# A change to a kernel

A Trainium2 kernel in raw Bass. Each change is traced through the code before it is run; then its result is given, and at the end why.

## The inputs

From the reference program:

~~~python
kernel_name = 'mk_recurrent_d1_jaxref_r8_0bddac'
_drawn_inputs = setup_inputs
def setup_inputs(seed: int=0):
    np.random.seed(seed)
    _w = jnp.asarray
    def _L0_attn_setup():
        import jax, jax.numpy as jnp
        import numpy as np
        DIM = 256
        HEADS = 32
        WINDOW = 8
        B = 4
        N = 197
        def _local_mask(w, n):
            i = jnp.arange(n)[:, None]
            j = jnp.arange(n)[None, :]
            d = jnp.abs(i - j).astype(jnp.float32)
            in_win = (j >= i - w) & (j < i + w)
            return jnp.where(in_win, (w - d / 2.0) / w, 0.0)
        key = jax.random.key(seed)
        k1, k2, k3, k4 = jax.random.split(key, 4)
        x = jax.random.normal(k1, (B, N, DIM), dtype=jnp.float32)
        qkv_w = jax.random.normal(k2, (3 * DIM, DIM), dtype=jnp.float32) * 0.02
        proj_w = jax.random.normal(k3, (DIM, DIM), dtype=jnp.float32) * 0.02
        proj_b = jax.random.normal(k4, (DIM,), dtype=jnp.float32) * 0.02
        return {'x': x, 'qkv_w': qkv_w, 'proj_w': proj_w, 'proj_b': proj_b}
    _L0_attn_in = _L0_attn_setup()
    def _L0_ffn_setup():
        import jax, jax.numpy as jnp
        import numpy as np
        SEQ, BS, D, F, E = (128, 2, 256, 256, 8)
        key = jax.random.key(seed)
        ks = jax.random.split(key, 8)
        s = 0.02
        return {'hidden_states': jax.random.normal(ks[0], (SEQ, BS, D), jnp.float32), 'router_w': jax.random.normal(ks[1], (D, E), jnp.float32) * s, 'gate_w': jax.random.normal(ks[2], (E, D, F), jnp.float32) * s, 'up_w': jax.random.normal(ks[3], (E, D, F), jnp.float32) * s, 'down_w': jax.random.normal(ks[4], (E, F, D), jnp.float32) * s, 'shared_gate_w': jax.random.normal(ks[5], (D, F), jnp.float32) * s, 'shared_up_w': jax.random.normal(ks[6], (D, F), jnp.float32) * s, 'shared_down_w': jax.random.normal(ks[7], (F, D), jnp.float32) * s}
    _L0_ffn_in = _L0_ffn_setup()
    _d = {'L0_attn_x': _L0_attn_in['x'], 'L0_attn_qkv_w': _L0_attn_in['qkv_w'], 'L0_attn_proj_w': _L0_attn_in['proj_w'], 'L0_attn_proj_b': _L0_attn_in['proj_b'], 'L0_ffn_router_w': _L0_ffn_in['router_w'], 'L0_ffn_gate_w': _L0_ffn_in['gate_w'], 'L0_ffn_up_w': _L0_ffn_in['up_w'], 'L0_ffn_down_w': _L0_ffn_in['down_w'], 'L0_ffn_shared_gate_w': _L0_ffn_in['shared_gate_w'], 'L0_ffn_shared_up_w': _L0_ffn_in['shared_up_w'], 'L0_ffn_shared_down_w': _L0_ffn_in['shared_down_w']}
    _x0 = _d['L0_attn_x']
    _d['L0_attn_x'] = jax.random.normal(jax.random.fold_in(jax.random.key(seed), 1), (8, 512, 256), dtype=_x0.dtype)
    del _x0
    return _d
def setup_inputs(seed=0):
    import zlib
    import numpy as np
    out = dict(_drawn_inputs(seed))
    spreads = {}
    factors = {'L0_attn_qkv_w': 8.0,
     'L0_attn_proj_w': 8.0,
     'L0_attn_proj_b': 8.0,
     'L0_ffn_router_w': 8.0,
     'L0_ffn_gate_w': 8.0,
     'L0_ffn_up_w': 8.0,
     'L0_ffn_down_w': 8.0,
     'L0_ffn_shared_gate_w': 8.0,
     'L0_ffn_shared_up_w': 8.0,
     'L0_ffn_shared_down_w': 8.0}
    for name, (base, spread) in spreads.items():
        noise = np.random.default_rng([zlib.crc32(name.encode()), seed]).standard_normal(out[name].shape)
        drawn = base * np.exp(spread * noise) if base else spread * noise
        out[name] = jnp.asarray(drawn.astype(out[name].dtype))
    for name, factor in factors.items():
        out[name] = (out[name] * factor).astype(out[name].dtype)
    return out
~~~

## The kernel

This version passes the check below. Parts that the changes do not touch are left out, as marked.

~~~python
from contextlib import ExitStack
import numpy as np
import concourse.bass as bass
from concourse import mybir
F32 = mybir.dt.float32
BF16 = mybir.dt.bfloat16
I32 = mybir.dt.int32
U32 = mybir.dt.uint32
ALU = mybir.AluOpType
ACT = mybir.ActivationFunctionType
AX = mybir.AxisListType.X
P = 128
BATCH, SEQ, C = 8, 512, 256
H, HD = 32, 8
WIN = 8
NTOK = BATCH * SEQ
T = NTOK // P
KC = C // P
E, F = 8, 256
NT = T + E
EPS = 1e-5
NEG = -3e38
QB = 32
KW = QB + 2 * WIN - 1
KP = 64
HS = 4
G = H // HS
U = NTOK // (2 * QB)
UB = SEQ // (2 * QB)
HALF = 256
KH = HALF + 2 * WIN
NH = NTOK // HALF
UH = HALF // (2 * QB)
PADW = WIN + SEQ + 24
# ... lines 35 to 46 stand in the diff
C_STAY = C_BIAS + C
C_TRI, C_ONE = C_STAY, C_STAY + P
# ... lines 49 to 51 left out
C_END = C_MASK + 3 * KW
# ... lines 53 to 60 left out
    at = np.arange(KW)[None, :] - (np.arange(P) % QB)[:, None]
# ... lines 62 to 71 left out
    at = block % (SEQ // QB)
    return 1 if at == 0 else 2 if at == SEQ // QB - 1 else 0
def key_pieces(n):
    found = []
    for i in range(2):
        block = block_of(n, i)
        first = block // (SEQ // QB) * SEQ
        lo, hi = block * QB - WIN, block * QB - WIN + KW
        for t in range(T):
            a, b = max(lo, t * P, first), min(hi, t * P + P, first + SEQ)
            if a < b:
                found.append((i, i * KP + a - lo, t, a - t * P, b - a))
    return found
# ... lines 85 to 114 stand in the diff
          const, out, xs_dram, ys_dram):
    ctx = ExitStack()
    with ctx:
        def sb(name, shape, dt=F32):
            return ctx.enter_context(nc.sbuf_tensor(name, shape, dt))
        def sem(name):
            return ctx.enter_context(nc.semaphore(name))
        X = sb("X", [P, T, C])
        xnT = sb("xnT", [P, BATCH, KC, PADW])
        SH0 = sb("SH0", [P, 4, C])
        qc = sb("qc", [P, KC, HALF])
        kc = sb("kc", [P, KC, KH])
        qBD = [sb(f"qBD{i}", [P, KC, HALF // QB, HS, QB]) for i in range(2)]
        kBD = [sb(f"kBD{i}", [P, KC, HS, KH]) for i in range(2)]
# ... lines 129 to 131 left out
        VB = [sb(f"VB{i}", [P, 2, C]) for i in range(2)]
        O = sb("O", [P, KC, 2, HS, HD])
        OT = [sb(f"OT{i}", [P, KC * 2, 2, QB]) for i in range(2)]
# ... lines 135 to 140 left out
        wsdn = sb("wsdn", [P, KC, C])
        wrt = sb("wrt", [P, KC, E])
# ... lines 143 to 155 stand in the diff
        identb = sb("identb", [P, P], BF16)
        maskb = sb("maskb", [P, 3, G, KW], BF16)
# ... lines 158 to 162 left out
        mv = sb("mv", [P, 8, T])
        stats = sb("stats", [P, T, 6])
        rt = EB[:, 0:4 * T * E].rearrange("p (k c) -> p k c", k=4)
        at = 4 * T * E
        lg = EB[:, at:at + T * E].rearrange("p (t e) -> p t e", e=E)
# ... lines 168 to 171 left out
        Y = [EB[:, i * CT * C:(i + 1) * CT * C] for i in range(3)]
        XR = [EB[:, (3 + i) * CT * C:(4 + i) * CT * C] for i in range(3)]
        ident = cst[:, C_ID:C_ID + P]
        mw = cst[:, C_M:C_M + KW]
        bias = cst[:, C_BIAS:C_BIAS + C]
        tri = rcst[:, C_TRI - C_STAY:C_TRI - C_STAY + P]
        ones = rcst[:, C_ONE - C_STAY:C_ONE - C_STAY + P]
        maskf = rcst[:, C_MASK - C_STAY:].rearrange("p (m k) -> p m k", m=3)
        psS = ctx.enter_context(nc.psum_tensor("psS", [P, 2, 512], F32))
# ... lines 181 to 188 stand in the diff
            return rows[:, k:k + CT, :]
        s_x = [sem(f"s_x{i}") for i in range(len(GROUPS))]
# ... lines 191 to 197 stand in the diff
        m_full = [sem(f"m_full{i}") for i in range(2)]
        a_qk, a_S, a_mul, a_max, a_sub, a_exp, a_T, a_PT, a_V, a_PV, a_sum, a_rec, a_nrm, a_OT, a_s = (
# ... lines 200 to 212 stand in the diff
        def freed(eng, job):
            kind, i = job
            if kind in ("q", "k0", "k1"):
# ... lines 216 to 221 stand in the diff
                eng.wait_ge(a_V, i + 1)
            elif kind == "xb":
                eng.wait_ge(b_hT, i + 1)
            elif kind == "sg":
                eng.wait_ge(f_ag, 2 * (i // UB) + i % UB // 2 + 1)
            elif kind == "su":
                eng.wait_ge(f_hT, 2 * (i // UB) + i % UB // 2 + 1)
            elif kind == "sd":
                eng.wait_ge(f_sh, 2 * (i // UB) + i % UB - 3)
            elif kind == "xc":
# ... lines 232 to 239 stand in the diff
            for i, (lo, hi) in enumerate(GROUPS):
                sp.dma_start(X[:, lo:hi, :], x_tiles[:, lo:hi, :]).then_inc(s_x[i], 16)
# ... lines 242 to 282 stand in the diff
                return sp.value_load(etabi[0:1, i:i + 1], min_val=0, max_val=E - 1)
            def load_weights(i):
                e = expert(i)
                if i >= 2:
                    full(sp, ("xb", i - 2))
                for w, c0 in ((gate_w, 0), (up_w, F)):
                    sp.dma_start(egu[:, i % 2, :, c0:c0 + F],
# ... lines 290 to 299 stand in the diff
                sp.dma_start(stage[:, i % 4, :], xs_dram[i * P:(i + 1) * P, :]).then_inc(b_in[i % 4], 16)
            def load_x(c):
                b = c % 3
                if c == 0:
                    full(sp, ("xc", NT - 1))
                if c >= 3:
                    sp.wait_ge(d_st[b], 16 * (c // 3))
                sp.dma_start(XR[b].rearrange("p (t c) -> p t c", t=CT), x_tiles[:, c * CT:(c + 1) * CT, :]).then_inc(d_x[b], 16)
            def store(c):
                b = c % 3
# ... lines 310 to 363 stand in the diff
            def scatter(t):
                pool.wait_ge(r_row, t + 1)
                pool.indirect_dma_start(xs_dram, bass.IndirectOffsetOnAxis(ap=slot[:, t:t + 1], axis=0),
                                        X[:, t, :], None).then_inc(r_scat[t // (T // SENDS)], 16)
            def subtract(n):
                pool.wait_ge(a_max, n + 1)
                s = Sx[n % 3][:, :, 0:KW]
                nc.gpsimd.tensor_tensor(s, s, mx[n % 3][:, :].unsqueeze(2).broadcast_to([P, 2 * G, KW]),
                                        ALU.subtract).then_inc(a_sub, 1)
            def gather(c):
                b = c % 3
                if c == 0:
# ... lines 376 to 398 stand in the diff
        def _(act):
# ... lines 400 to 411 stand in the diff
                    if h >= 1:
                        act.wait_ge(x_q[(h - 1) % 2], 256 * ((h - 1) // 2 + 1))
# ... lines 414 to 420 stand in the diff
                s = Sx[n % 3][:, :, 0:KW]
# ... lines 422 to 443 left out
            def x_out(i):
                ps = full(act, ("xa", i))
                if i >= 2:
                    full(act, ("xb", i - 2))
                copy(xT[:, i % 2, :, :], ps[:, 0:C].rearrange("p (k c) -> p k c", k=KC)).then_inc(b_xT, 1)
            def gate_out(i):
                ps = full(act, ("xb", i))
                if i >= 1:
                    act.wait_ge(b_ea, i)
                nc.scalar.activation(et[:, :], ps[:, 0:F], ACT.Tanh, scale=0.5).then_inc(b_et, 1)
            def y_out(i):
                ps = full(act, ("xc", i))
                if i >= 3:
                    act.wait_ge(b_st[i % 3], 16 * (i // 3))
# ... lines 458 to 506 stand in the diff
            copy, reduce = nc.vector.tensor_copy, nc.vector.tensor_reduce
# ... lines 508 to 512 left out
            def moments(i):
                dve.wait_ge(s_x[i], 16)
# ... lines 515 to 522 stand in the diff
                tt(m(3), me, mo, ALU.subtract)
                step(tt(m(4), m2e, m2o, ALU.add))
                ts(m(0), m(0), 0.5, None, ALU.mult)
                step(tt(m(3), m(3), m(3), ALU.mult))
                step(ts(m(4), m(4), 1.0 / C, EPS, ALU.mult, ALU.add))
                step(ts(m(3), m(3), 0.25, None, ALU.mult))
# ... lines 529 to 563 stand in the diff
                first = rcst[:, C_FIRST - C_STAY:C_FIRST - C_STAY + E].unsqueeze(1).broadcast_to([P, T, E])
                step(tt(v3(0), v3(0), first, ALU.mult))
                step(reduce(mv[:, 3, :], v3(0), AX, ALU.max))
                tt(v3(1), first, mv[:, 3, :].unsqueeze(2).broadcast_to([P, T, E]), ALU.is_equal).then_inc(r_oh, 1)
            def score():
                dve.wait_ge(r_tanh, 1)
                ts(mv[:, 7, :], mv[:, 5, :], 0.5, 0.5, ALU.mult, ALU.add).then_inc(r_sce, 1)
# ... lines 571 to 594 left out
            def table():
# ... lines 596 to 598 left out
                step(ts(etabs[:, :], etabs[:, :], float(E - 1), None, ALU.min))
                copy(etabi[:, :], etabs[:, :]).then_inc(r_tab, 1)
# ... lines 601 to 607 stand in the diff
                tt(s, psS[:, :, 0:BW].rearrange("p i (g k) -> p i g k", k=KW),
                   mw.unsqueeze(1).unsqueeze(1).broadcast_to([P, 2, G, KW]), ALU.mult).then_inc(a_mul, 1)
            def largest(n):
                dve.wait_ge(a_mul, n + 1)
# ... lines 612 to 625 stand in the diff
                reduce(sm[:, :], Sx[n % 3][:, :, 0:KW], AX, ALU.add).then_inc(a_sum, 1)
                dve.wait_ge(a_sum, n + 1)
                nc.vector.reciprocal(rs[n % 2][:, :, :, :], sm[:, :].rearrange("p (j r i) -> p j i r", j=KC, r=HS)).then_inc(a_rec, 1)
            def divide(n):
                dve.wait_ge(a_PV, n + 1)
                dve.wait_ge(a_rec, n + 1)
                v = psV[:, :, 0:8 * VC].rearrange("p j (k c) -> p j k c", c=VC)
                inverse = rs[n % 2][:, :, :, :].rearrange("p j i r -> p j (i r)")
                o = O[:, :, :, :, :].rearrange("p j i r d -> p j (i r) d")
                for h in range(HS):
                    rows = slice(QB * h, QB * h + QB)
                    last = tt(o[rows], v[rows, :, :, HD * h:HD * h + HD],
# ... lines 638 to 645 left out
            def shared(kind, n):
# ... lines 647 to 651 left out
                else:
                    dve.wait_ge(f_ag, 2 * b + c + 1)
                    if b >= 1 and c == 0:
                        full(dve, ("sd", (b - 1) * UB + 5))
# ... lines 656 to 709 stand in the diff
            def bank(job):
                if JOB[job] >= 2:
                    freed(pe, ORDER[JOB[job] - 2])
                return psM[JOB[job] % 2]
# ... lines 714 to 739 stand in the diff
                            last = mm(ps[:, j * HALF:(j + 1) * HALF], wqkv[:, kc, j * P:(j + 1) * P],
                                      xnT[:, b, kc, WIN + at:WIN + at + HALF], start=kc == 0, stop=kc == KC - 1)
                else:
                    j = int(kind[1])
                    for kc in range(KC):
                        last = mm(ps[:, 0:KH], wqkv[:, kc, C + j * P:C + (j + 1) * P],
                                  xnT[:, b, kc, at:at + KH], start=kc == 0, stop=kc == KC - 1)
                posted(last, (kind, h))
            def scores(n):
# ... lines 749 to 760 stand in the diff
                    mm(psS[:, i, 0:BW], identb[:, :], maskb[:, mask_kind(block), :, :].rearrange("p g k -> p (g k)"),
                       start=True, stop=False)
                    for j in range(KC):
                        last = mm(psS[:, i, j * HS * KW:(j + 1) * HS * KW], qBD[h % 2][:, j, k, :, :].rearrange("p s q -> p (s q)"),
# ... lines 765 to 774 left out
            def values(t):
                ps = bank(("v", t))
                at = WIN + t % 4 * P
                for kc in range(KC):
                    last = mm(ps[:, 0:C], xnT[:, t // 4, kc, at:at + P], wqkv[:, kc, 2 * C:3 * C], start=kc == 0, stop=kc == KC - 1)
                posted(last, ("v", t))
# ... lines 781 to 788 stand in the diff
                    rows = psV[:, g // HS, 0:8 * VC].rearrange("p (i r c) -> p i r c", i=2, c=VC)
                    last = mm(rows[:, :, g % HS, :], PTs[n % 2][:, g, :], VB[n % 2][:, :, g * VC:(g + 1) * VC], start=True, stop=True)
                last.then_inc(a_PV, 1)
# ... lines 792 to 821 left out
            def expert_rows(i):
                ps = bank(("xa", i))
                pe.wait_ge(b_in[i % 4], 16 * (i // 4 + 1))
                for kc in range(KC):
                    last = flip(ps[:, kc * P:(kc + 1) * P], stage[:, i % 4, kc * P:(kc + 1) * P], ident)
                posted(last, ("xa", i))
            def expert_up(i):
                ps = bank(("xb", i))
                pe.wait_ge(b_xT, i + 1)
                pe.wait_ge(b_wg[i % 2], 32 * (i // 2 + 1))
                for f in range(2 * F // P):
                    for kc in range(KC):
                        last = mm(ps[:, f * P:(f + 1) * P], egu[:, i % 2, kc, f * P:(f + 1) * P], xT[:, i % 2, kc, :],
                                  start=kc == 0, stop=kc == KC - 1)
                posted(last, ("xb", i))
# ... lines 837 to 884 stand in the diff
        "L0_ffn_up_w", "L0_ffn_down_w", "L0_ffn_shared_gate_w", "L0_ffn_shared_up_w", "L0_ffn_shared_down_w"]
# ... lines 886 to 893 left out
def kernel(**inputs):
# ... lines 895 to 899 left out
    for name in _INS:
        a = _np.ascontiguousarray(laid_out(name, _np.asarray(inputs[name])))
        arrays["in_" + name] = a
        args.append(nc.dram_tensor("in_" + name, a.shape, F32, kind="ExternalInput").ap())
    arrays["const"] = constants(_np.asarray(inputs["L0_attn_proj_b"]))
    args.append(nc.dram_tensor("const", (P, C_END), F32, kind="ExternalInput").ap())
    args.append(nc.dram_tensor("out_0", (BATCH * SEQ, C), F32, kind="ExternalOutput").ap())
    for name, shape in (("xs_dram", (NT * P, C)), ("ys_dram", (NT * P, C))):
        args.append(nc.dram_tensor(name, shape, F32, kind="Internal").ap())
# ... lines 909 to 911 left out
~~~

## The check

Each version is built for the chip and then run in the instruction-level simulator with its race detector on. The run must end, and the outputs must be finite and agree with the reference within bounds. A version can fail by a data race, a semaphore race, a deadlock, NaN or inf, wrong values, a read of memory that it has not written, or a refusal by the build. The simulator fills memory that was never written with NaN and refuses most reads of bytes that still belong to an earlier tile.

## Change 1, to the kernel above

~~~diff
--- before.py
+++ after.py
@@ -35,12 +35,19 @@
 VC = HS * HD
 BW = G * KW
 GROUPS = ((0, 4), (4, 12), (12, 20), (20, 28), (28, 32))
+BT = SEQ // P
+LN = ((0, BT), (BT, T))
 SENDS = 4
-E0 = 13
+ROUTE = BATCH
+SENT = ROUTE + 2
+SPS = 5
+E0 = SENT + 8
+NP = NT // 2
+EARLY = 4
 CT = 2
 NC = T // CT
-LAST = U + 4
-C_STEP = E0 + NT + 2
+LAST = U + 3
+C_STEP = E0 + NP + 2
 C_ID = 0
 C_M = C_ID + P
 C_BIAS = C_M + KW
@@ -85,30 +92,38 @@
 PIECES = [len(key_pieces(n)) for n in range(U)]
 def spread(n):
     return 16 * sum(PIECES[n % 2:n + 1:2])
+def pair_at(n, lag):
+    p = n - E0 - lag
+    return (2 * p, 2 * p + 1) if 0 <= p < NP else ()
 def jobs_of(n):
+    if n == -1:
+        return [("tp", 0), ("tp", 1), ("q", 0), ("k0", 0), ("k1", 0)]
     found = []
-    if n < 0:
-        if n == -1:
-            found = [("q", 0), ("k0", 0), ("k1", 0)]
-        return found
     h = n // UH + 1
-    if h < NH and n % UH < 3:
-        found.append((("q", "k0", "k1")[n % UH], h))
-    if n == 0:
+    if h < NH and n % UH == 0:
+        found += [("q", h), ("k0", h)]
+    if h < NH and n % UH == 1:
+        found.append(("k1", h))
+    if 1 <= n < BATCH:
+        found += [("tp", 2 * n), ("tp", 2 * n + 1)]
+    if n == ROUTE:
         found.append(("cnt", 0))
-    if 0 <= n - E0 < NT:
-        found.append(("xa", n - E0))
+    found += [("xc", i) for i in pair_at(n, 2)]
     if n == 0 or (n % 2 and n // 2 + 1 < T):
         found.append(("v", (n + 1) // 2))
-    if 0 <= n - 1 - E0 < NT:
-        found.append(("xb", n - 1 - E0))
+    found += [("xb", i) for i in pair_at(n, 1)]
     if n < U and n % UB < 6:
         found.append((("sg", "su", "sg", "su", "sd", "sd")[n % UB], n))
-    if 0 <= n - 2 - E0 < NT:
-        found.append(("xc", n - 2 - E0))
+    found += [("xa", i) for i in pair_at(n, 0)]
+    if n < BATCH:
+        found.append(("lg", n))
     if n >= 5 and n % 2 == 1 and (n - 5) // 2 < T:
         found.append(("pr", (n - 5) // 2))
     return found
+def silu_at(n):
+    return [c for c in range(NC) if max(C_STEP + 1 + c, 2 * BT * (c // 2) + 5 + c % 2) == n]
+def result_at(n):
+    return [c for c in range(NC) if max(C_STEP + 2 + c, 4 * c + 7) == n]
 ORDER = [job for n in range(-1, LAST + 1) for job in jobs_of(n)]
 JOB = {job: k for k, job in enumerate(ORDER)}
 def build(nc, x, wqkv_d, wproj_d, router_w, gate_w, up_w, down_w, sgate_w, sup_w, sdown_w,
@@ -143,13 +158,15 @@
         tg = sb("tg", [P, SEQ])
         ag = sb("ag", [P, SEQ])
         hTs = sb("hTs", [P, KC, SEQ])
-        EB = sb("EB", [P, 2 * KC * 2 * F + 3 * KC * C])
+        EB = sb("EB", [P, 2 * KC * 2 * F + 2 * KC * C])
+        S0 = sb("S0", [P, EARLY, C])
+        blank = sb("blank", [P, C])
         egu = EB[:, 0:2 * KC * 2 * F].rearrange("p (b k f) -> p b k f", b=2, k=KC)
-        edn = EB[:, 2 * KC * 2 * F:].rearrange("p (b k c) -> p b k c", b=3, k=KC)
+        edn = EB[:, 2 * KC * 2 * F:].rearrange("p (b k c) -> p b k c", b=2, k=KC)
         stage = sb("stage", [P, 4, C])
         xT = sb("xT", [P, 2, KC, P])
         et = sb("et", [P, F])
-        ea = sb("ea", [P, F])
+        ea = sb("ea", [P, 2, F])
         ehT = sb("ehT", [P, 2, KC, P])
         yb = sb("yb", [P, 3, C])
         cst = sb("cst", [P, C_STAY])
@@ -181,8 +198,6 @@
         psT = ctx.enter_context(nc.psum_tensor("psT", [P, 2, 512], F32))
         psV = ctx.enter_context(nc.psum_tensor("psV", [P, 2, 512], F32))
         psM = [ctx.enter_context(nc.psum_tensor(f"psM{i}", [P, 512], F32)) for i in range(2)]
-        psN = [psS[:, 0, :], psS[:, 1, :], psT[:, 0, :], psT[:, 1, :]]
-        psL = psV[:, 0, :]
         def shared_rows(t):
             b, k = divmod(t, SEQ // P)
             rows = SH0 if b == 0 else xnT[:, b - 1].rearrange("p k c -> p (k c)")[:, 0:4 * C].rearrange("p (t c) -> p t c", c=C)
@@ -191,7 +206,7 @@
         s_const, s_wq, s_ws, s_wr, s_fill, s_zero, s_cast = (
             sem("s_" + n) for n in ("const", "wq", "ws", "wr", "fill", "zero", "cast"))
         s_dve, s_bn, s_var, s_sqrt = (sem("s_" + n) for n in ("dve", "bn", "var", "sqrt"))
-        n_xn, n_tr, n_xT, n_lg, n_lgc = (sem("n_" + n) for n in ("xn", "tr", "xT", "lg", "lgc"))
+        n_xn, n_xT, n_lgc = (sem("n_" + n) for n in ("xn", "xT", "lgc"))
         r_sc, r_tanh, r_sce, r_oh, r_cnt, r_slot, r_row, r_tab = (
             sem("r_" + n) for n in ("sc", "tanh", "sce", "oh", "cnt", "slot", "row", "tab"))
         r_scat = [sem(f"r_scat{i}") for i in range(SENDS)]
@@ -200,13 +215,15 @@
             sem("a_" + n) for n in ("qk", "S", "mul", "max", "sub", "exp", "T", "PT", "V", "PV", "sum", "rec", "nrm", "OT", "s"))
         x_q, x_k, x_v = ([sem(f"x_{n}{i}") for i in range(2)] for n in ("q", "k", "v"))
         f_tg, f_ag, f_hT, f_sh = (sem("f_" + n) for n in ("tg", "ag", "hT", "sh"))
-        b_in, b_wd, b_st = ([sem(f"b_{n}{i}") for i in range(k)] for n, k in (("in", 4), ("wd", 3), ("st", 3)))
+        b_in, b_wd, b_st = ([sem(f"b_{n}{i}") for i in range(k)] for n, k in (("in", 4), ("wd", 2), ("st", 3)))
         b_wg = [sem(f"b_wg{i}") for i in range(2)]
         b_xT, b_et, b_ea, b_hT, b_y = (sem("b_" + n) for n in ("xT", "et", "ea", "hT", "y"))
         d_y, d_x, d_st = ([sem(f"d_{n}{i}") for i in range(3)] for n in ("y", "x", "st"))
         d_z, d_t, d_w, d_g, d_o = (sem("d_" + n) for n in ("z", "t", "w", "g", "o"))
         x_tiles = x.rearrange("(t p) c -> p t c", p=P)
         out_v = out.rearrange("(t p) c -> p t c", p=P)
+        def attended(t):
+            return S0[:, t:t + 1, :] if t < EARLY else X[:, t:t + 1, :]
         def full(eng, job):
             eng.wait_ge(m_full[JOB[job] % 2], JOB[job] // 2 + 1)
             return psM[JOB[job] % 2]
@@ -216,6 +233,10 @@
                 eng.wait_ge(a_qk, 3 * i + ("q", "k0", "k1").index(kind) + 1)
             elif kind == "cnt":
                 eng.wait_ge(r_cnt, 1)
+            elif kind == "tp":
+                eng.wait_ge(n_xT, i + 1)
+            elif kind == "lg":
+                eng.wait_ge(n_lgc, i + 1)
             elif kind == "xa":
                 eng.wait_ge(b_xT, i + 1)
             elif kind == "v":
@@ -232,8 +253,6 @@
                 eng.wait_ge(b_y, i + 1)
             else:
                 eng.wait_ge(a_s, i + 1)
-        def combine_at(n):
-            return [c for c in range(NC) if max(C_STEP + c * 3 // 4, 7 + 2 * CT * c) == n]
         block = ctx.enter_context(nc.Block())
         @block.sync
         def _(sp):
@@ -242,41 +261,35 @@
                 if i == 0:
                     sp.dma_start(cst[:, :], const[:, 0:C_STAY]).then_inc(s_const, 16)
                     sp.dma_start(rcst[:, :], const[:, C_STAY:C_END]).then_inc(s_const, 16)
-                if i == 1:
-                    sp.dma_start(wrt[:, :, :], router_w.rearrange("(k p) f -> p k f", p=P)).then_inc(s_wr, 16)
                     sp.dma_start(wqkv[:, :, :], wqkv_d.rearrange("(k p) f -> p k f", p=P)).then_inc(s_wq, 16)
             for dst, src in ((wsgu[:, :, 0:F], sgate_w), (wsgu[:, :, F:2 * F], sup_w), (wsdn[:, :, :], sdown_w)):
                 sp.dma_start(dst, src.rearrange("(k p) f -> p k f", p=P)).then_inc(s_ws, 16)
+            sp.dma_start(wrt[:, :, :], router_w.rearrange("(k p) f -> p k f", p=P)).then_inc(s_wr, 16)
             sp.dma_start(wp[:, :, :], wproj_d).then_inc(s_ws, 16)
-            sp.wait_ge(s_zero, 1)
-            for i in range(NT // 4):
+            sp.wait_ge(s_zero, 2)
+            def fill(i):
                 sp.dma_start(xs_dram[i * 4 * P:(i + 1) * 4 * P, :].rearrange("(p r) c -> p r c", r=4),
-                             qBD[1][:, 0, :, :, :].rearrange("p b s q -> p (b s q)").rearrange("p (r c) -> p r c", r=4)).then_inc(s_fill, 16)
-            sp.wait_ge(s_zero, 3)
+                             blank[:, :].unsqueeze(1).broadcast_to([P, 4, C])).then_inc(s_fill, 16)
             def spread_q(h):
                 sp.wait_ge(a_qk, 3 * h + 1)
                 if h >= 2:
                     sp.wait_ge(a_S, UH * (h - 1))
-                if h == 1:
-                    sp.wait_ge(s_fill, 16 * (NT // 4))
                 for r in range(HS):
                     for s in range(HS):
                         p0 = 32 * r + 8 * s
                         sp.dma_start(qBD[h % 2][p0:p0 + 8, :, :, s, :],
                                      qc[p0:p0 + 8, :, :].rearrange("p k (b q) -> p k b q", q=QB)).then_inc(x_q[h % 2], 16)
-            def spread_k(h):
-                sp.wait_ge(a_qk, 3 * h + 3)
+            def spread_k(h, j):
+                sp.wait_ge(a_qk, 3 * h + 2 + j)
                 if h >= 2:
                     sp.wait_ge(a_S, UH * (h - 1))
                 for r in range(HS):
                     p0 = 32 * r
-                    sp.dma_start(kBD[h % 2][p0:p0 + 32, :, r, :], kc[p0:p0 + 32, :, :]).then_inc(x_k[h % 2], 16)
+                    sp.dma_start(kBD[h % 2][p0:p0 + 32, j, r, :], kc[p0:p0 + 32, j, :]).then_inc(x_k[h % 2], 16)
             def spread_v(n):
                 sp.wait_ge(a_V, 1 + max(t for _, _, t, _, _ in key_pieces(n)))
                 if n >= 2:
                     sp.wait_ge(a_PV, n - 1)
-                else:
-                    sp.wait_ge(s_zero, 3)
                 for i, key, t, row, k in key_pieces(n):
                     sp.dma_start(VB[n % 2][key:key + k, i, :], vS[row:row + k, t % 3, :]).then_inc(x_v[n % 2], 16)
             def expert(i):
@@ -290,10 +303,10 @@
                                  w[bass.ds(e, 1)].rearrange("e (k p) f -> p (e k) f", p=P)).then_inc(b_wg[i % 2], 16)
             def load_down(i):
                 e = expert(i)
-                if i >= 3:
-                    full(sp, ("xc", i - 3))
-                sp.dma_start(edn[:, i % 3, :, :],
-                             down_w[bass.ds(e, 1)].rearrange("e (k p) c -> p (e k) c", p=P)).then_inc(b_wd[i % 3], 16)
+                if i >= 2:
+                    full(sp, ("xc", i - 2))
+                sp.dma_start(edn[:, i % 2, :, :],
+                             down_w[bass.ds(e, 1)].rearrange("e (k p) c -> p (e k) c", p=P)).then_inc(b_wd[i % 2], 16)
             def load_rows(i):
                 if i >= 4:
                     full(sp, ("xa", i - 4))
@@ -310,54 +323,59 @@
                 sp.wait_ge(d_o, c + 1)
                 sp.dma_start(out_v[:, c * CT:(c + 1) * CT, :], XR[b].rearrange("p (t c) -> p t c", t=CT)).then_inc(d_st[b], 16)
             spread_q(0)
-            spread_k(0)
+            spread_k(0, 0)
+            spread_k(0, 1)
             for n in range(LAST + 1):
                 h = n // UH + 1
                 if h < NH and n % UH == 1:
                     spread_q(h)
-                if h < NH and n % UH == 3:
-                    spread_k(h)
-                e = n - E0
-                if e == -2:
+                    spread_k(h, 0)
+                if h < NH and n % UH == 2:
+                    spread_k(h, 1)
+                for c in result_at(n - 1):
+                    store(c)
+                    if c + 3 < NC:
+                        load_x(c + 3)
+                if 0 <= n - 1 < U:
+                    spread_v(n - 1)
+                for i in range(2 * n - 4, 2 * n - 2):
+                    if 0 <= i < NT // 4:
+                        fill(i)
+                if n == E0 - 1:
                     for k in range(SENDS):
                         sp.wait_ge(r_scat[k], 16 * (T // SENDS))
                     sp.wait_ge(r_tab, 1)
                     sp.wait_ge(s_cast, 2)
-                    load_weights(0)
-                    load_down(0)
-                    for i in range(3):
+                    for i in range(2):
                         load_rows(i)
-                if 1 <= e + 1 < NT:
-                    load_weights(e + 1)
-                if 0 <= n - 1 < U:
-                    spread_v(n - 1)
-                if 1 <= e + 1 < NT:
-                    load_down(e + 1)
-                if 3 <= e + 3 < NT:
-                    load_rows(e + 3)
-                if n == C_STEP - 1:
+                for i in pair_at(n + 1, 0):
+                    if i >= 2:
+                        load_rows(i)
+                for i in pair_at(n, 1):
+                    load_down(i)
+                for i in pair_at(n, 0):
+                    load_weights(i)
+                if n == C_STEP:
                     for c in range(3):
                         load_x(c)
-                for c in combine_at(n):
-                    store(c)
-                    if c + 3 < NC:
-                        load_x(c + 3)
+            for c in result_at(LAST):
+                store(c)
             for b in range(3):
                 sp.wait_ge(d_st[b], 16 * len(range(b, NC, 3)))
         @block.gpsimd
         def _(pool):
             zero = nc.gpsimd.memset
-            zero(qBD[1][:, :, :, :, :], 0.0).then_inc(s_zero, 1)
+            zero(blank[:, :], 0.0)
             zero(xnT[:, :, :, 0:WIN], 0.0)
             zero(xnT[:, :, :, WIN + SEQ:PADW], 0.0).then_inc(s_zero, 1)
-            zero(qBD[0][:, :, :, :, :], 0.0)
-            for k in kBD:
-                zero(k[:, :, :, :], 0.0)
+            for i in range(2):
+                zero(qBD[i][:, :, :, :, :], 0.0)
+                zero(kBD[i][:, :, :, :], 0.0)
+            for v in VB:
+                zero(v[:, :, :], 0.0)
             for s in Sx:
-                zero(s[:, :, :], 0.0)
-            for v in VB:
-                blank = zero(v[:, :, :], 0.0)
-            blank.then_inc(s_zero, 1)
+                cleared = zero(s[:, :, :], 0.0)
+            cleared.then_inc(s_zero, 1)
             pool.wait_ge(s_const, 16 * 2)
             nc.gpsimd.tensor_copy(identb[:, :], ident).then_inc(s_cast, 1)
             nc.gpsimd.tensor_copy(maskb[:, :, :, :], maskf.unsqueeze(2).broadcast_to([P, 3, G, KW])).then_inc(s_cast, 1)
@@ -376,23 +394,32 @@
                     for k in range(3):
                         pool.wait_ge(b_st[k], 16 * len(range(k, NT, 3)))
                 if c >= 3:
-                    pool.wait_ge(d_o, c - 2)
+                    pool.wait_ge(d_w, c - 2)
                 for k in range(CT):
                     t = c * CT + k
                     pool.indirect_dma_start(Y[b][:, k * C:(k + 1) * C], None, ys_dram,
                                             bass.IndirectOffsetOnAxis(ap=slot[:, t:t + 1], axis=0)).then_inc(d_y[b], 16)
-            subtract(0)
-            pool.wait_ge(s_fill, 16 * (NT // 4))
-            pool.wait_ge(r_slot, 1)
-            for n in range(1, LAST + 1):
-                for t in range((n - 1) * 4, min(n * 4, T)):
-                    scatter(t)
+            def combine(c):
+                b = c % 3
+                z = shared_rows(c * CT).rearrange("p t c -> p (t c)")
+                pool.wait_ge(d_y[b], 16 * CT * (c // 3 + 1))
+                pool.wait_ge(f_sh, c + 1)
+                nc.gpsimd.tensor_tensor(z, Y[b], z, ALU.add).then_inc(d_z, 1)
+            for n in range(LAST + 1):
                 if n < U:
                     subtract(n)
-                if n == C_STEP - 1:
+                for c in silu_at(n):
+                    combine(c)
+                if n == SENT:
+                    pool.wait_ge(s_fill, 16 * (NT // 4))
+                    pool.wait_ge(r_slot, 1)
+                for t in range((n - SENT) * SPS, min((n - SENT + 1) * SPS, T)):
+                    if t >= 0:
+                        scatter(t)
+                if n == C_STEP:
                     for c in range(3):
                         gather(c)
-                for c in combine_at(n):
+                for c in silu_at(n - 1):
                     if c + 3 < NC:
                         gather(c + 3)
         @block.scalar
@@ -400,12 +427,12 @@
             def copy(dst, src):
                 return nc.scalar.activation(dst, src, ACT.Copy)
             def rows_of(k):
-                act.wait_ge(n_tr, k + 1)
+                ps = full(act, ("tp", k))
                 if k == 0:
-                    act.wait_ge(s_zero, 2)
-                b, t = divmod(2 * k, SEQ // P)
+                    act.wait_ge(s_zero, 1)
+                b, t = divmod(2 * k, BT)
                 at = WIN + t * P
-                copy(xnT[:, b, :, at:at + 2 * P], psN[k % 4].rearrange("p (k c) -> p k c", k=KC)).then_inc(n_xT, 1)
+                copy(xnT[:, b, :, at:at + 2 * P], ps[:, :].rearrange("p (k c) -> p k c", k=KC)).then_inc(n_xT, 1)
             def qk_out(kind, h):
                 ps = full(act, (kind, h))
                 if kind == "q":
@@ -414,7 +441,7 @@
                     copy(qc[:, :, :], ps[:, :].rearrange("p (k c) -> p k c", k=KC)).then_inc(a_qk, 1)
                 else:
                     if h >= 1:
-                        act.wait_ge(x_k[(h - 1) % 2], 64 * ((h - 1) // 2 + 1))
+                        act.wait_ge(x_k[(h - 1) % 2], 128 * ((h - 1) // 2 + 1))
                     copy(kc[:, int(kind[1]), :], ps[:, 0:KH]).then_inc(a_qk, 1)
             def exps(n):
                 act.wait_ge(a_sub, n + 1)
@@ -458,49 +485,56 @@
                 copy(yb[:, i % 3, :], ps[:, 0:C]).then_inc(b_y, 1)
                 act.wait_ge(b_y, i + 1)
                 act.dma_start(ys_dram[i * P:(i + 1) * P, :], yb[:, i % 3, :]).then_inc(b_st[i % 3], 16)
-            def outer(c):
+            def silu(c):
                 act.wait_ge(d_z, c + 1)
                 z = shared_rows(c * CT).rearrange("p t c -> p (t c)")
                 nc.scalar.activation(Y[c % 3], z, ACT.Tanh, scale=0.5).then_inc(d_t, 1)
-            for i, (lo, hi) in enumerate(GROUPS):
+            def deviation(i):
+                lo, hi = LN[i]
                 act.wait_ge(s_var, i + 1)
                 nc.scalar.activation(mv[:, 2, lo:hi], mv[:, 1, lo:hi], ACT.Sqrt).then_inc(s_sqrt, 1)
-                for k in range(lo // 2, hi // 2):
-                    rows_of(k)
-                    if k == 4:
-                        for kind in ("q", "k0", "k1"):
-                            qk_out(kind, 0)
-            act.wait_ge(r_sc, 1)
-            nc.scalar.activation(mv[:, 5, :], mv[:, 4, :], ACT.Tanh, scale=0.5).then_inc(r_tanh, 1)
+            deviation(0)
+            rows_of(0)
+            rows_of(1)
+            for kind in ("q", "k0", "k1"):
+                qk_out(kind, 0)
+            deviation(1)
+            def score():
+                act.wait_ge(r_sc, 1)
+                nc.scalar.activation(mv[:, 5, :], mv[:, 4, :], ACT.Tanh, scale=0.5).then_inc(r_tanh, 1)
             def scale(t):
                 if t == 0:
                     act.wait_ge(r_sce, 1)
-                    act.wait_ge(n_tr, T // 2)
                 nc.scalar.activation(X[:, t, :], X[:, t, :], ACT.Copy, scale=mv[:, 7, t:t + 1]).then_inc(r_row, 1)
             for n in range(LAST + 1):
                 if 1 <= n <= U:
                     exps(n - 1)
-                for t in range(n * 4, min(n * 4 + 4, T)):
-                    scale(t)
                 for job in jobs_of(n):
                     if job[0] in ("q", "k0", "k1"):
                         qk_out(*job)
-                if 0 <= n - E0 < NT:
-                    x_out(n - E0)
+                    if job[0] == "tp":
+                        rows_of(job[1])
+                if n == ROUTE:
+                    score()
+                for t in range((n - SENT) * SPS, min((n - SENT + 1) * SPS, T)):
+                    if t >= 0:
+                        scale(t)
+                for i in pair_at(n, 2):
+                    y_out(i)
                 if 0 <= n - 2 < U:
                     pt_out(n - 2)
                 for job in jobs_of(n):
                     if job[0] == "v":
                         v_out(job[1])
-                if 0 <= n - 1 - E0 < NT:
-                    gate_out(n - 1 - E0)
+                for i in pair_at(n, 1):
+                    gate_out(i)
                 for job in jobs_of(n):
                     if job[0] in ("sg", "sd"):
                         shared(*job)
-                if 0 <= n - 2 - E0 < NT:
-                    y_out(n - 2 - E0)
-                for c in combine_at(n):
-                    outer(c)
+                for i in pair_at(n, 0):
+                    x_out(i)
+                for c in silu_at(n):
+                    silu(c)
         @block.vector
         def _(dve):
             tt, ts, stt = nc.vector.tensor_tensor, nc.vector.tensor_scalar, nc.vector.scalar_tensor_tensor
@@ -515,8 +549,8 @@
                 for t in range(*GROUPS[i]):
                     nc.vector.bn_stats(stats[:, t:t + 1, :], X[:, t:t + 1, :]).then_inc(s_bn, 1)
             def variance(i):
-                lo = slice(*GROUPS[i])
-                dve.wait_ge(s_bn, GROUPS[i][1])
+                lo = slice(*LN[i])
+                dve.wait_ge(s_bn, LN[i][1])
                 me, m2e, mo, m2o = (stats[:, lo, k] for k in (1, 2, 4, 5))
                 m = lambda k: mv[:, k, lo]
                 tt(m(0), me, mo, ALU.add)
@@ -529,35 +563,24 @@
                 step(tt(m(1), m(3), m(4), ALU.add))
                 copy(m(7), m(1)).then_inc(s_var, 1)
             def deviation(i):
-                m = lambda k: mv[:, k, slice(*GROUPS[i])]
+                m = lambda k: mv[:, k, slice(*LN[i])]
                 dve.wait_ge(s_sqrt, i + 1)
                 step(nc.vector.reciprocal(m(3), m(2)))
                 step(tt(m(3), m(3), m(1), ALU.mult))
                 step(tt(m(3), m(3), m(2), ALU.add))
                 step(ts(m(3), m(3), 0.5, None, ALU.mult))
                 step(nc.vector.reciprocal(m(6), m(3)))
-            def normalise(i):
-                for t in range(*GROUPS[i]):
+            def normalise(b):
+                for t in range(b * BT, b * BT + BT):
                     ins = ts(X[:, t, :], X[:, t, :], mv[:, 0, t:t + 1], mv[:, 6, t:t + 1], ALU.subtract, ALU.mult)
                     if t % 2:
                         ins.then_inc(n_xn, 1)
-            for i in range(len(GROUPS)):
-                if i == 0:
-                    moments(0)
-                    variance(0)
-                elif i + 1 < len(GROUPS):
-                    moments(i + 1)
-                deviation(i)
-                normalise(i)
-                if i == 0:
-                    moments(1)
-                if i + 1 < len(GROUPS):
-                    variance(i + 1)
+            def logits(b):
+                ps = full(dve, ("lg", b))
+                copy(lg[:, b * BT:(b + 1) * BT, :], ps[:, 0:BT * E].rearrange("p (t e) -> p t e", e=E)).then_inc(n_lgc, 1)
             v3 = lambda k: rt[:, k, :].rearrange("p (t e) -> p t e", e=E)
             def choose():
-                dve.wait_ge(n_lg, 1)
-                copy(lg[:, :, :], psL[:, 0:T * E].rearrange("p (t e) -> p t e", e=E)).then_inc(n_lgc, 1)
-                dve.wait_ge(n_lgc, 1)
+                dve.wait_ge(n_lgc, BATCH)
                 step(reduce(mv[:, 4, :], lg[:, :, :], AX, ALU.max))
                 copy(mv[:, 7, :], mv[:, 4, :]).then_inc(r_sc, 1)
                 step(tt(v3(0), lg[:, :, :], mv[:, 4, :].unsqueeze(2).broadcast_to([P, T, E]), ALU.is_ge))
@@ -601,7 +624,7 @@
             def weigh(n):
                 dve.wait_ge(a_S, n + 1)
                 if n == 0:
-                    dve.wait_ge(s_zero, 3)
+                    dve.wait_ge(s_zero, 2)
                 if n >= 3:
                     dve.wait_ge(a_T, n - 2)
                 s = Sx[n % 3][:, :, :].rearrange("p (g i) k -> p i g k", i=2)[:, :, :, 0:KW]
@@ -612,14 +635,18 @@
                 if n >= 3:
                     dve.wait_ge(a_sub, n - 2)
                 reduce(mx[n % 3][:, :], Sx[n % 3][:, :, 0:KW], AX, ALU.max).then_inc(a_max, 1)
+            def gate(i):
+                ps = full(dve, ("xb", i))
+                dve.wait_ge(b_et, i + 1)
+                if i >= 2:
+                    dve.wait_ge(b_hT, i - 1)
+                stt(ea[:, i % 2, :], et[:, :], 1.0, ps[:, 0:F], ALU.add, ALU.mult).then_inc(b_ea, 1)
             def gated(i):
                 ps = full(dve, ("xb", i))
-                dve.wait_ge(b_et, i + 1)
-                stt(ea[:, :], et[:, :], 1.0, ps[:, 0:F], ALU.add, ALU.mult).then_inc(b_ea, 1)
                 if i >= 2:
                     full(dve, ("xc", i - 2))
                 dve.wait_ge(b_ea, i + 1)
-                stt(ehT[:, i % 2, :, :].rearrange("p k t -> p (k t)"), ea[:, :], 0.5, ps[:, F:2 * F],
+                stt(ehT[:, i % 2, :, :].rearrange("p k t -> p (k t)"), ea[:, i % 2, :], 0.5, ps[:, F:2 * F],
                     ALU.mult, ALU.mult).then_inc(b_hT, 1)
             def total(n):
                 dve.wait_ge(a_exp, n + 1)
@@ -656,54 +683,68 @@
                     stt(hTs[:, c, :], ag[:, :], 0.5, ps[:, :], ALU.mult, ALU.mult).then_inc(f_hT, 1)
             def attention(t):
                 ps = full(dve, ("pr", t))
-                dve.wait_ge(r_scat[t // (T // SENDS)], 16 * (T // SENDS))
-                tt(X[:, t, :], ps[:, 0:C], bias, ALU.add).then_inc(a_s, 1)
-            def rows2(t):
-                return X[:, t:t + CT, :].rearrange("p t c -> p (t c)")
-            def combine(c):
-                b = c % 3
-                z = shared_rows(c * CT).rearrange("p t c -> p (t c)")
-                dve.wait_ge(d_y[b], 16 * CT * (c // 3 + 1))
-                dve.wait_ge(f_sh, c + 1)
-                tt(z, Y[b], z, ALU.add).then_inc(d_z, 1)
-            def finish(c):
+                if t >= EARLY:
+                    dve.wait_ge(r_scat[t // (T // SENDS)], 16 * (T // SENDS))
+                tt(attended(t), ps[:, 0:C].unsqueeze(1), bias.unsqueeze(1), ALU.add).then_inc(a_s, 1)
+            def silu(c):
                 b = c % 3
                 z = shared_rows(c * CT).rearrange("p t c -> p (t c)")
                 dve.wait_ge(d_t, c + 1)
-                stt(Y[b], Y[b], 1.0, z, ALU.add, ALU.mult).then_inc(d_w, 1)
+                stt(z, Y[b], 1.0, z, ALU.add, ALU.mult).then_inc(d_w, 1)
+            def result(c):
+                b, t = c % 3, CT * c
+                s = (S0[:, t:t + CT, :] if t < EARLY else X[:, t:t + CT, :]).rearrange("p t c -> p (t c)")
                 dve.wait_ge(a_s, CT * c + CT)
                 dve.wait_ge(d_w, c + 1)
-                stt(Y[b], Y[b], 0.5, rows2(CT * c), ALU.mult, ALU.mult).then_inc(d_g, 1)
+                stt(s, shared_rows(t).rearrange("p t c -> p (t c)"), 0.5, s, ALU.mult, ALU.mult).then_inc(d_g, 1)
                 dve.wait_ge(d_x[b], 16 * (c // 3 + 1))
                 dve.wait_ge(d_g, c + 1)
-                tt(XR[b], Y[b], XR[b], ALU.add).then_inc(d_o, 1)
-            choose()
-            score()
+                tt(XR[b], s, XR[b], ALU.add).then_inc(d_o, 1)
+            moments(0)
+            variance(0)
+            deviation(0)
+            normalise(0)
+            for i in range(1, len(GROUPS)):
+                moments(i)
             for n in range(LAST + 1):
                 if n < U:
                     weigh(n)
                     largest(n)
                 if n == 0:
+                    variance(1)
+                    deviation(1)
+                if n + 1 < BATCH:
+                    normalise(n + 1)
+                if n == ROUTE:
                     rank()
                     tiles_of()
+                if n == ROUTE + 1:
+                    score()
                     slots()
+                if n == ROUTE + 2:
                     table()
                 if 0 <= n - 2 < U:
                     total(n - 2)
-                if 0 <= n - 1 - E0 < NT:
-                    gated(n - 1 - E0)
-                for c in combine_at(n):
-                    combine(c)
+                for i in pair_at(n, 1):
+                    gate(i)
+                for i in pair_at(n, 1):
+                    gated(i)
+                for c in silu_at(n):
+                    silu(c)
                 if 0 <= n - 3 < U:
                     divide(n - 3)
                     turned(n - 3)
                 for job in jobs_of(n):
                     if job[0] in ("sg", "su"):
                         shared(*job)
+                    if job[0] == "lg":
+                        logits(job[1])
                     if job[0] == "pr":
                         attention(job[1])
-                for c in combine_at(n):
-                    finish(c)
+                if n == ROUTE - 1:
+                    choose()
+                for c in result_at(n):
+                    result(c)
         @block.tensor
         def _(pe):
             mm, flip = nc.tensor.matmul, nc.tensor.transpose
@@ -714,26 +755,27 @@
             def posted(last, job):
                 last.then_inc(m_full[JOB[job] % 2], 1)
             def rows(k):
+                ps = bank(("tp", k))
                 pe.wait_ge(n_xn, k + 1)
-                if k >= 4:
-                    pe.wait_ge(n_xT, k - 3)
                 for kc in range(KC):
                     for i in range(2):
-                        last = flip(psN[k % 4][:, (2 * kc + i) * P:(2 * kc + i + 1) * P],
-                                    X[:, 2 * k + i, kc * P:(kc + 1) * P], ident)
-                last.then_inc(n_tr, 1)
-            def logits(k):
-                pe.wait_ge(n_xT, k + 1)
-                for t in (2 * k, 2 * k + 1):
-                    at = WIN + t % 4 * P
+                        last = flip(ps[:, (2 * kc + i) * P:(2 * kc + i + 1) * P], X[:, 2 * k + i, kc * P:(kc + 1) * P], ident)
+                posted(last, ("tp", k))
+            def logits(b):
+                ps = bank(("lg", b))
+                pe.wait_ge(n_xT, 2 * b + 2)
+                if b == 0:
+                    pe.wait_ge(s_wr, 16)
+                for t in range(BT):
+                    at = WIN + t * P
                     for kc in range(KC):
-                        last = mm(psL[:, t * E:(t + 1) * E], xnT[:, t // 4, kc, at:at + P], wrt[:, kc, :],
+                        last = mm(ps[:, t * E:(t + 1) * E], xnT[:, b, kc, at:at + P], wrt[:, kc, :],
                                   start=kc == 0, stop=kc == KC - 1)
-                if k == T // 2 - 1:
-                    last.then_inc(n_lg, 1)
+                posted(last, ("lg", b))
             def project(kind, h):
                 ps = bank((kind, h))
                 b, at = h // 2, h % 2 * HALF
+                pe.wait_ge(n_xT, 2 * b + 2)
                 if kind == "q":
                     for j in range(KC):
                         for kc in range(KC):
@@ -749,12 +791,11 @@
                 h, u = divmod(n, UH)
                 if n == 0:
                     pe.wait_ge(s_cast, 2)
-                    pe.wait_ge(n_xT, T // 2)
                 if n >= 1:
                     pe.wait_ge(a_mul, n)
                 if u == 0:
                     pe.wait_ge(x_q[h % 2], 256 * (h // 2 + 1))
-                    pe.wait_ge(x_k[h % 2], 64 * (h // 2 + 1))
+                    pe.wait_ge(x_k[h % 2], 128 * (h // 2 + 1))
                 for i in range(2):
                     block = block_of(n, i)
                     k = block % (HALF // QB)
@@ -781,8 +822,6 @@
             def weighted(n):
                 pe.wait_ge(a_PT, n + 1)
                 pe.wait_ge(x_v[n % 2], spread(n))
-                if n == 0:
-                    pe.wait_ge(n_lgc, 1)
                 if n >= 1:
                     pe.wait_ge(a_nrm, n)
                 for g in range(G):
@@ -837,48 +876,45 @@
             def expert_down(i):
                 ps = bank(("xc", i))
                 pe.wait_ge(b_hT, i + 1)
-                pe.wait_ge(b_wd[i % 3], 16 * (i // 3 + 1))
+                pe.wait_ge(b_wd[i % 2], 16 * (i // 2 + 1))
                 for fc in range(KC):
-                    last = mm(ps[:, 0:C], ehT[:, i % 2, fc, :], edn[:, i % 3, fc, :], start=fc == 0, stop=fc == KC - 1)
+                    last = mm(ps[:, 0:C], ehT[:, i % 2, fc, :], edn[:, i % 2, fc, :], start=fc == 0, stop=fc == KC - 1)
                 posted(last, ("xc", i))
             pe.wait_ge(s_const, 16 * 2)
-            for k in range(T // 2):
-                rows(k)
-                if k == 2:
-                    pe.wait_ge(s_wr, 16)
-                if k >= 2:
-                    logits(k - 2)
-                if k == 4:
-                    pe.wait_ge(s_wq, 16)
-                    for kind in ("q", "k0", "k1"):
-                        project(kind, 0)
-            logits(T // 2 - 2)
-            logits(T // 2 - 1)
+            rows(0)
+            rows(1)
+            pe.wait_ge(s_wq, 16)
+            for kind in ("q", "k0", "k1"):
+                project(kind, 0)
             for n in range(LAST + 1):
                 if n < U:
                     scores(n)
                 for job in jobs_of(n):
                     if job[0] in ("q", "k0", "k1"):
                         project(*job)
-                if n == 0:
+                    if job[0] == "tp":
+                        rows(job[1])
+                if n == ROUTE:
                     counts()
-                if 0 <= n - E0 < NT:
-                    expert_rows(n - E0)
+                for i in pair_at(n, 2):
+                    expert_down(i)
                 if 0 <= n - 2 < U:
                     turn(n - 2)
                 for job in jobs_of(n):
                     if job[0] == "v":
                         values(job[1])
-                if 0 <= n - 1 - E0 < NT:
-                    expert_up(n - 1 - E0)
+                for i in pair_at(n, 1):
+                    expert_up(i)
                 if 0 <= n - 3 < U:
                     weighted(n - 3)
                 for job in jobs_of(n):
                     if job[0] in ("sg", "su", "sd"):
                         shared(*job)
-                if 0 <= n - 2 - E0 < NT:
-                    expert_down(n - 2 - E0)
+                for i in pair_at(n, 0):
+                    expert_rows(i)
                 for job in jobs_of(n):
+                    if job[0] == "lg":
+                        logits(job[1])
                     if job[0] == "pr":
                         output(job[1])
 _INS = ["L0_attn_x", "L0_attn_qkv_w", "L0_attn_proj_w", "L0_ffn_router_w", "L0_ffn_gate_w",
~~~

### Trace

1. Hunks in order.
- Constants: BT=4, LN=((0,4),(4,32)), ROUTE=8, SENT=10, E0=18, NP=20, LAST=67, C_STEP=40.
- `jobs_of`: new psM jobs tp and lg, experts in pairs; `silu_at`, `result_at`.
- EB shrinks to 3072 floats, edn 2 slots; new S0, blank; ea 2 slots.
- psN, psL, n_tr, n_lg dropped; b_wd 2; `attended`; `freed` for tp, lg.
- SP: loads reordered, s_zero counts, `fill` from blank, `spread_k(h, j)`, new loop.
- Pool: memsets, `combine` moved here, gather waits d_w, scatter from step 10.
- ACT: `rows_of` on psM, x_k 128, `silu`, loop.
- DVE: statistics over LN, `logits`, `gate`/`gated`, `silu`, `result`, loop.
- PE: `rows`, `logits` through `bank`, n_xT wait in `project`, loop.

2. Does EB hold its views? egu takes 0:2048, edn 2048:3072. Y and XR end at 6·512 = 3072, an exact fit. rt and lg end at 1280; lines 168 to 171 are left out. SBUF grows by 4+1+1−2 = 4 KiB per partition; the total cannot be formed.

3. s_zero. Value 1 follows the xnT pads, 2 follows the last Sx memset. `rows_of(0)` waits 1, `weigh(0)` waits 2, and SP waits 2 before any spread or fill, which covers blank, qBD, kBD and VB. Each memset runs on the same partitions per core. The fill source repeats with step 0; the Trainium skill, "DMA: Bandwidth & Descriptors", allows a repeating source. Fills run at n=2..6, ten in all, and Pool waits 160 at n=10.

4. Prologue. DVE: moments(0), variance(0), ACT sqrt, normalise(0) gives n_xn=2. PE: tp0, tp1, q0 (waits n_xT≥1 through `freed`, then 2). ACT then blocks in `deviation(1)` on s_var=2, which DVE gives after `weigh(0)`. scores(0) needs only a_qk=3, already given, the SP spreads and Pool's s_cast=2. No cycle forms.

5. Job order. PE issues q/k, tp, cnt, xc, v, xb, shared, xa, lg, pr, the order of `jobs_of`. Step 7: tp14, tp15, v4, lg7, pr1; normalise(7) ran in DVE step 6. Step 8: q3, k0, cnt, sg8; `choose` ended DVE step 7 with r_oh. In lg the four groups share one bank, but each closes before the next `start`, which clears bits and leaves data.

6. Removed waits.
- `pe.wait_ge(n_xT, T // 2)`: `project` for h=2b at n=8b−4 waits n_xT≥2b+2; values(4b) at 8b−1 and sg at 8b follow it on PE.
- `act.wait_ge(n_tr, T // 2)` before `scale` overwrites X: r_sce follows r_tanh, r_sc, n_lgc=8, and lg7 waited n_xT≥16, so every transpose had finished.
- n_lgc in `weighted(0)`: psV no longer holds logits.

7. x_k. Each h adds 4·16 twice, 128. PE and ACT wait 128·(h//2+1). Can h+2 fill that count early? Its spreads wait a_S≥4(h+1) and a_qk≥3(h+2)+2, both behind those waits. spread_k(h,0) reads kc[:,0] while ACT writes kc[:,1], disjoint columns. The next k0 copy waits for all 128.

8. Routing. ACT `score` at n=8 reads mv[:,4] and writes mv[:,5]; DVE `score` at n=9 waits r_tanh. `rank` and `tiles_of` now run before that wait; their bodies are left out. Scatter covers tiles 0–4 at n=10, 5–9 at 11, 30–31 at 16. attention(t) runs at n=2t+5: t=0..3 write S0, t=4 at n=13 waits r_scat[0]=128, reached after step 11; t=8 at n=21. SP waits all r_scat and r_tab at n=17, before egu overwrites rt and lg at n=18.

9. Expert pairs, p=0: rows loaded n=17, xa and weights n=18, xb and down weights n=19, xc n=20. Last pair p=19: xc at n=39.
- egu[i%2]: `full(sp, ("xb", i - 2))`; edn[i%2]: `full(sp, ("xc", i - 2))`; stage: xa i−4, one step earlier.
- et: `gate_out(i+1)` waits b_ea≥i+1, given by gate(i). ea[i%2]: `b_hT ≥ i−1`. ehT: xc i−2, issued earlier in the same PE step.
- Does xb i+1 depend on gated(i)? Its bank waits the job two back, an xc or v freed by ACT. The job after the pair waits b_hT≥i+1, which DVE gives once both gates ran.
- Banks: ACT reads bank A, DVE reads A after b_et; ACT reads bank B after b_ea, and DVE reads B after the next b_et. The two never share a bank.
- SP step n: `spread_v(n-1)` waits weighted(n−3) of PE step n, which needs only loads of step n−1. load_down and load_weights wait xc and xb of step n, issued earlier still.

10. Combine. silu_at: c=0 at 41, 11 at 52, 13 at 54, 14 at 61, 15 at 62. result_at: c=0 at 42, 11 at 53, 12 at 55, 15 at 67, where pr31 also falls and `attention` precedes `result`. f_sh≥c+1 comes from sd at 8b+4 and 8b+5, a step before. Chain on slot b: gather, d_y, Pool `z = Y + z` (all SBUF, legal for GpSimd), d_z, ACT tanh into Y, d_t, DVE `z = (Y+1)·z`, d_w. gather(c+3) waits d_w≥c+1, the last read of Y. The first gathers wait all b_st; load_x(0) waits xc 39, so EB is free. load_x(c+3) waits d_st after store(c); the final store follows the loop.

11. Can DVE `silu(c)` stall its own step? It waits the end of ACT step n. ACT step n needs PE jobs up to sg/sd, which need divide(n−4) and banks freed by ACT or by DVE step n−1. All lie earlier. Pool gathers wait d_w of step n−1.

12. Values. Before: 0.5·(tanh+1)·z·attention + x. Now s = z'·0.5·s with z' = (tanh+1)·z, then XR = s + XR: the same. `result` reads s after a_s≥2c+2, z' after d_w, and s again after d_g. The `[P,1,C]` shapes in `attention` agree, with one PSUM input.

13. No printed line leaves an access unordered or a wait unmet. The riskiest new access is the in-place `scale` of X after losing its n_tr wait, closed by `act.wait_ge(r_sce, 1)` through `dve.wait_ge(n_lgc, BATCH)`. What remains open lies in lines left out: the mv rows of `rank` and the SBUF total. The version is expected to pass.

Verdict before the run: it passes the check (chance of passing: 77 in 100).

### Result

The version failed with a data race.

~~~text
RaceCondition: Single-core race (core 0)
WRITE(O) without proper synchronization with prior op READ(O) which is DVE instruction #894, but this WRITE is only synchronized with DVE instructions through #893.
Prior Instruction I-5864 : DVE StreamTranspose wait:S[a_nrm]>=63 out=[dt.float32@OT1_set:[[256, 128], [64, 4], [1, 32]]] in=[dt.float32@O_set:[[128, 128], [1, 128]]]  update:S[a_OT]++1
Current Instruction I-5870 : DVE TensorTensor wait:S[a_rec]>=64 out=[dt.float32@O_set:[[128, 32], [1, 128]]] in=[dt.float32@psV_set:[[1024, 32], [512, 2], [32, 8], [1, 8]], dt.float32@rs1_set:[[16, 32], [1, 16], [0, 8]]] op=AluOpType.mult 
~~~

## Trying a fix

The message is a write-after-read on O: prior #894 is the transpose of `turned(62)`, which raises a_OT to 63; the current write belongs to `divide(63)`, waiting a_rec>=64. `a_PV` brings back only #893, since `weighted(63)` waits a_nrm>=63, given by `divide(62)` before the transpose. Up to step 65, self-waits in `largest` or `total` cover the transpose. Step 66 has neither. Formerly `combine_at` put c=14 at max(55+10, 63)=65, where `finish` waited its own `d_g` after `turned(62)`. The new `return [c for c in range(NC) if max(C_STEP + 2 + c, 4 * c + 7) == n]` puts c=14 at 63 and none at 65. A repair must order every `divide(n)` after `turned(n-1)`; a wait for a_OT at n does so whatever the schedule. The other printed step 66 and 67 accesses show no such gap.

~~~diff
--- before.py
+++ after.py
@@ -655,4 +655,6 @@
                 nc.vector.reciprocal(rs[n % 2][:, :, :, :], sm[:, :].rearrange("p (j r i) -> p j i r", j=KC, r=HS)).then_inc(a_rec, 1)
             def divide(n):
+                if n >= 1:
+                    dve.wait_ge(a_OT, n)
                 dve.wait_ge(a_PV, n + 1)
                 dve.wait_ge(a_rec, n + 1)
~~~

Before `divide(63)` writes O, DVE now waits a_OT>=63, the count raised by the transpose that reads it. That transpose stands earlier in the same queue, so the wait cannot deadlock, and no space is added. The count of one per `turned` is likely, as its body is left out, and the message's a_nrm>=63 with a single whole-O transpose supports it. Only steps 66 and 67 and the comparison of values remain unseen. Chance of passing: 88 in 100.

The patched version passed the check.

The run confirms that the wait on `a_OT` in `divide` closes the race and that the rest of the version passes; the patched version was not run on a chip. It cures the fault: `divide(63)` now waits for the transpose itself. For smaller n the wait repeats an order that `largest` or `total` already gave. No part of the change is given up. No printed line shows another place to mend.

## Why change 1 failed

The race message shows it: on DVE a write needs a semaphore path from the earlier read, or an explicit drain, even when both are on one engine. Before the change, `total` inside the loop and `finish` in its tail gave that path to the single buffer `O` by the way.

Harm on a chip is not settled. The Trainium skill, "VectorE: DVE Perf Modes", measures stale data for same-engine read-after-write; this case is write-after-read (not run).

The trace in hindsight. No step visited `O`. Step 6, "Removed waits", looked at deleted waits, while the waits that mattered live on in `result` and only moved to an earlier step. Step 10 computed `result_at` correctly ("12 at 55, 15 at 67") but used it only for the Y, XR and z chain. It never compared the schedule with the old `combine_at`.

Step 13, "No printed line leaves an access unordered", is false. So is its next claim but one, "What remains open lies in lines left out": the unordered write stands in the printed `divide`. The step assumed that unchanged functions stayed safe when the loop around them changed.

The body of `turned` is left out. Still, `O` is printed as one buffer, `divide` is printed with only the `a_PV` and `a_rec` waits, and `turned(n - 3)` follows it. Listing DVE steps 64 to 67 would have shown `weigh`, `largest` and `total` dropping out, so that step 66 opens with `divide(63)`.

To carry over. When a change moves work between the steps of a raw Bass pipeline loop, list each engine's instructions in the last steps, where the stages drop out. For each buffer that the loop rewrites, name the wait, or the chain of waits, that orders the write after the last read of the same bytes, same engine included.
